# A change to a kernel

A Trainium2 kernel in raw Bass. Each change is traced through the code before it is run; then its result is given, and at the end why.

## The inputs

From the reference program:

~~~python
kernel_name = 'mk_macaron_d2_jaxref_r8_d2c130'
~~~

The reference program's inputs, by name, type and shape:

~~~text
L0_attn_x: float32 [8, 512, 128]
L0_attn_W_in: float32 [400, 128]
L0_attn_conv_w: float32 [384, 4]
L0_attn_conv_b: float32 [384]
L0_attn_A_param: float32 [16]
L0_attn_dt_bias: float32 [16]
L0_attn_W_out: float32 [128, 128]
L0_ffn_w_gate: float32 [8, 128]
L0_ffn_W1: float32 [8, 128, 512]
L0_ffn_b1: float32 [8, 512]
L0_ffn_W2: float32 [8, 512, 128]
L0_ffn_b2: float32 [8, 128]
L1_attn_W_q: float32 [128, 128]
L1_attn_W_k: float32 [128, 128]
L1_attn_W_v: float32 [128, 128]
L1_ffn_wqkv: float32 [2, 128, 1536]
L1_ffn_q_scale: float32 [2, 64]
L1_ffn_k_scale: float32 [2, 64]
L1_ffn_wo: float32 [2, 512, 128]
L1_ffn_ln_g: float32 [2, 128]
L1_ffn_ln_b: float32 [2, 128]
L1_ffn_w1: float32 [2, 128, 682]
L1_ffn_b1: float32 [2, 682]
L1_ffn_w2: float32 [2, 341, 128]
L1_ffn_b2: float32 [2, 128]
~~~

## The kernel

This version passes the check below. Parts that the changes do not touch are left out, as marked.

~~~python
import math
from contextlib import ExitStack
import numpy as np
import concourse.bass as bass
from concourse import mybir
F32 = mybir.dt.float32
F32R = mybir.dt.float32r
BF16 = mybir.dt.bfloat16
ALU = mybir.AluOpType
ACT = mybir.ActivationFunctionType
AX = mybir.AxisListType
P = 128
NB = 8
T = 512
TT = T // P
NE = 8
HC = 4
# ... lines 18 to 20 left out
WIN = 64
NW = T // WIN
HP = 4
NHD = 8
DH = 64
HID = 341
MC = 3
# ... lines 28 to 34 left out
GROUP = 4
# ... lines 36 to 40 left out
ROWS = NE * REGION + P
# ... lines 42 to 50 left out
START = 1
class Phase(ExitStack):
# ... lines 53 to 56 left out
    def sem(self, name):
        self.sems.append(self.nc.alloc_semaphore(name=name))
        return self.sems[-1]
# ... lines 60 to 62 left out
    def block(self):
        engines = (self.nc.tensor, self.nc.scalar, self.nc.vector, self.nc.gpsimd)
        for i, s in enumerate(self.sems):
            engines[i % len(engines)].sem_inc(s, START)
# ... lines 67 to 84 left out
def store_phase(nc, m, out):
    with Phase(nc) as c:
        xout = c.enter_context(nc.sbuf_tensor("out_tokens", [P, NB * TT, P], F32))
        turned = c.sem("out_turned")
        ready = c.sem("out_ready")
# ... lines 90 to 93 left out
        def _(pe):
            for b in range(NB):
                if b >= 2:
                    pe.wait_ge(ready, b - 1)
# ... lines 98 to 102 left out
        def _(act):
            for b in range(NB):
                act.wait_ge(turned, b + 1)
                act.activation(xout[:, b * TT:(b + 1) * TT, :].rearrange("p t d -> p (t d)"),
                               m.ps[:, b % 2, :], ACT.Copy).then_inc(ready, 1)
        @block.sync
        def _(sp):
            for b in range(NB):
                sp.wait_ge(ready, b + 1)
                sp.dma_start(dst[:, b * TT:(b + 1) * TT, :], xout[:, b * TT:(b + 1) * TT, :]).then_inc(written, 16)
            sp.wait_ge(written, 16 * NB)
class Norm:
    def __init__(self, nc, c, m, name, cb, vb, shift=False, switch=False, own=True):
# ... lines 116 to 119 left out
        sem = lambda n: c.sem(f"{name}_{n}")
        self.taken, self.centred, self.squared = sem("taken"), sem("centred"), sem("squared")
        self.varied, self.logged, self.scaled, self.normed = sem("varied"), sem("logged"), sem("scaled"), sem("normed")
        self.zeroed = sem("zeroed")
    def start(self, eng):
        if self.shift:
            eng.memset(self.xs[P // 2:, 0:1], 0.0).then_inc(self.zeroed, 1)
            eng.wait_ge(self.zeroed, START + 1)
    def take(self, eng, n, src, b, after=None):
# ... lines 129 to 164 left out
def moe_phase(nc, m, app, w, route, x_sorted, y_tokens, x_in_hbm, consts):
    XB, UB, GB, YB = 0, [1, 2], [3, 4], [5, 6]
    TURNS, LB, PB, CB, BACK = 4, (4, 7), (5, 6), 6, (7, 0)
    ROUND = RING * GROUP
    NR, ODD = NTILE // ROUND, NTILE % ROUND
    ahead = lambda q, upto: q % GROUP == 1 and (upto == ROUND or q // GROUP + 1 < upto // GROUP)
    PART = 2
    GROUPS = [(0, 1), (1, NH_SEQ), (NH_SEQ, NB)]
# ... lines 173 to 177 left out
    with Phase(nc) as c:
        name = f"moe{app}"
        sb = lambda n, s, d=F32: c.enter_context(nc.sbuf_tensor(f"{name}_{n}", s, d))
        sem = lambda n: c.sem(f"{name}_{n}")
# ... lines 182 to 189 left out
        x_turned, xh_done, split, up_done, biased = (sem(n) for n in ("x_turned", "xh_done", "split", "up_done", "biased"))
# ... lines 191 to 237 left out
        parts = [slice(e, e + PART) for e in range(0, NE, PART)]
        half_of = lambda t, e: t[e.start // (NE // 2)][:, e.start % (NE // 2):e.start % (NE // 2) + e.stop - e.start]
        raw1_of, raw2_of = lambda e: half_of(raw1, e), lambda e: half_of(raw2, e)
        by_tile = lambda lo, hi: slice(lo * TT, hi * TT)
# ... lines 242 to 246 left out
        def _(pe):
# ... lines 248 to 259 left out
            def score(b):
# ... lines 261 to 265 left out
                for t in range(TT):
                    at = (b * TT + t) * NE
                    mm = pe.matmul(m.ps[:, LB[i % len(LB)], at:at + NE], m.x[:, b * T + t * P:b * T + (t + 1) * P], w.gate_c[:],
# ... lines 269 to 283 left out
            def turn_x(i, k):
                pe.wait_ge(x_in[k % RING], START + 16 * GROUP * (i + k // RING + 1))
                pe.wait_ge(split, START + RING * i + k)
# ... lines 287 to 289 left out
            def up(i, q, e):
                if q % GROUP == 0:
                    pe.wait_ge(split, START + RING * i + q // GROUP + 1)
# ... lines 293 to 304 left out
            def down(i, q, e):
# ... lines 306 to 309 left out
                for k in range(HC):
                    at = lambda n: flat[:, bass.ds(e * (HC * 2 * P) + k * 2 * P, n)]
                    pe.matmul(bank[:, :2 * P], gh[:, q % 2, k, :], at(2 * P), start=k == 0, stop=False)
                    mm = pe.matmul(bank[:, :P], gl[:, q % 2, k, :], at(P), start=False, stop=k == HC - 1)
                mm.then_inc(down_done, 1)
            def round_of(i, first=False, upto=ROUND):
                es = held(nc, mybir.EngineType.PE, route.owner, ROUND * i, upto + GROUP, NE - 1)
                for q in range(upto):
                    up(i, q, es[q + GROUP])
                    if ahead(q, upto):
# ... lines 320 to 363 left out
            pe.wait_ge(split, START + NTILE // GROUP)
# ... lines 365 to 372 left out
        def _(act):
# ... lines 374 to 378 left out
            def deviations(b):
                act.wait_ge(meaned, START + b + 1)
                for t in range(TT):
                    at = b * TT + t
                    sq = act.activation(squares[b % NH_SEQ][:, t, :], source(b)[:, t, :], ACT.Square, bias=nmean[:, at:at + 1],
                                        accum_out=spread[:, at:at + 1])
                sq.then_inc(squared, 1)
            def scales(i):
                at = by_tile(*GROUPS[i])
                act.wait_ge(squared, START + GROUPS[i][1])
                act.activation(spread_log[:, at], spread[:, at], ACT.Ln, bias=m.eps[:, 0:1], scale=1.0 / P).then_inc(logged, 1)
                act.wait_ge(logged, START + i + 1)
                act.activation(rstd[:, at], spread_log[:, at], ACT.Exp, scale=-0.5).then_inc(deviated, 1)
# ... lines 392 to 403 left out
            if first:
# ... lines 405 to 410 left out
                act.dma_start(m.before[:], consts["before"]).then_inc(rest_in, 16)
# ... lines 412 to 452 left out
            def round_of(i, first=False, upto=ROUND):
                for q in range(upto):
                    if ahead(q, upto):
# ... lines 456 to 476 left out
        def _(dve):
# ... lines 478 to 483 left out
            def means(b):
                at = by_tile(b, b + 1)
# ... lines 486 to 489 left out
                step(dve.tensor_reduce(sums[:, at], source(b), AX.X, ALU.add))
                dve.tensor_scalar(nmean[:, at], sums[:, at], -1.0 / P, None, ALU.mult).then_inc(meaned, 1)
# ... lines 492 to 502 left out
            def select(i):
                lo, hi = GROUPS[i]
                n = (hi - lo) * TT
                z, v, r, at = gap[:, by_tile(lo, hi), :], vote[:, :n, :], rest[:, :n, :], marked_at[:, :n]
# ... lines 507 to 510 left out
                step(dve.tensor_reduce(at, v, AX.X, ALU.max))
                step(dve.tensor_tensor(won[:, 0], v, wide(at), ALU.is_equal))
# ... lines 513 to 516 left out
                step(dve.tensor_reduce(at, v, AX.X, ALU.max))
                step(dve.tensor_tensor(won[:, 1], v, wide(at), ALU.is_equal))
# ... lines 519 to 532 left out
            def norms(b):
                for t in range(TT):
                    at = b * TT + t
                    xn = dve.tensor_scalar(route.xt[:, 0, b, t, :P], source(b)[:, t, :], nmean[:, at:at + 1], rstd[:, at:at + 1],
                                           ALU.add, ALU.mult)
                xn.then_inc(normed, 1)
            def positions(i):
                lo, hi = GROUPS[i]
                at, filled_to = by_tile(lo, hi), base[:, 0, :]
# ... lines 542 to 546 left out
                step(dve.tensor_tensor(got[:, :, :n, :], picked[:, :, at, :], pos[:, :n, :].unsqueeze(1).to_broadcast([P, TOP, n, NE]),
# ... lines 548 to 559 left out
            def tables():
                flat = lambda t: t[:].rearrange("o h e -> o (h e)")
                tile_no = m.steps[0:1, CAP // P:CAP // P + LATE]
                def sum_to(lo, hi):
                    n = hi - lo
                    step(dve.tensor_tensor(prior[:, lo:hi], m.before[0:1].unsqueeze(1).to_broadcast([1, n, NE, NE]),
# ... lines 566 to 593 left out
                step(dve.tensor_copy(route.rows[:, GROUP:GROUP + EARLY], row[:, 0, :EARLY]), False)
                step(dve.tensor_copy(route.rows[:, GROUP + EARLY:], row[:, 1, :]), False)
# ... lines 596 to 609 left out
            step(dve.memset(route.rows[:, :GROUP], 0), False)
# ... lines 611 to 652 left out
            def keep_x(i, k):
                dve.wait_ge(xh_done, START + RING * i + k + 1)
                dve.tensor_copy(goal[:, bass.ds(ROUND * i + GROUP * k, GROUP)], xs[:, k % RING, :, P]).then_inc(aimed, 1)
                dve.tensor_tensor(xl[:, k % 2, :, :].rearrange("p t d -> p (t d)"), m.ps[:, XB, :],
                                  xh[:, k % 2, :, :].rearrange("p t d -> p (t d)"), ALU.subtract).then_inc(split, 1)
# ... lines 658 to 672 left out
            def round_of(i, first=False, upto=ROUND):
                es = held(nc, mybir.EngineType.DVE, route.owner, ROUND * i, upto + GROUP, NE - 1)
                for q in range(upto):
# ... lines 676 to 678 left out
                    if ahead(q, upto):
# ... lines 680 to 748 left out
        def _(sp):
            def load(n, at):
# ... lines 751 to 756 left out
                for t in range(GROUP):
                    sp.dma_start(xs[:, n % RING, t, :], x_sorted[bass.ds(at[t], P), :]).then_inc(x_in[n % RING], 16)
            def rows_of(n):
                return held(nc, mybir.EngineType.SP, route.rows, GROUP * (n + 1), GROUP, ROWS - P)
# ... lines 761 to 767 left out
            if first:
# ... lines 769 to 771 left out
                for i, e in enumerate(parts):
                    sp.dma_start(raw1_of(e), consts["L0_ffn_W1"][e].rearrange("e d h -> d e h")).then_inc(w1_in[i], 16)
                    for k in range(e.start, e.stop):
                        sp.dma_start(raw2_of(slice(k, k + 1))[:, 0, :, :], consts["L0_ffn_W2"][k].rearrange("(k p) d -> p k d", p=P)).then_inc(w2_in[i], 16)
# ... lines 776 to 780 left out
            at = held(nc, mybir.EngineType.SP, tails, 0, NE, ROWS - P)
            for e in range(NE):
                sp.dma_start(x_sorted[bass.ds(at[e], P), :], m.blank[:]).then_inc(m.tail_out, 16)
# ... lines 784 to 793 left out
def moe_route(nc, c):
# ... lines 795 to 797 left out
    route.owner, route.rows = sb("owner", [1, NTILE + GROUP], mybir.dt.int32), sb("rows", [1, NTILE + GROUP], mybir.dt.int32)
# ... lines 799 to 810 left out
def ssm_phase(nc, m, ins, route):
    with Phase(nc) as c:
        sb = lambda n, s, d=F32: c.enter_context(nc.sbuf_tensor(f"ssm_{n}", s, d))
        sem = lambda n: c.sem(f"ssm_{n}")
# ... lines 815 to 838 left out
        ins_in, zeroed, stepped, conved = sem("ins_in"), sem("zeroed"), sem("stepped"), sem("conv_in")
# ... lines 840 to 849 left out
        def _(sp):
            for t, n in LOADS:
                sp.dma_start(t[:], ins[n]).then_inc(ins_in, 16)
            sp.wait_ge(zeroed, START + 1)
# ... lines 854 to 858 left out
        def _(pool):
            pool.memset(w_dt[:], 0.0).then_inc(zeroed, 1)
            pool.memset(raw[:, :, 0:3], 0.0).then_inc(zeroed, 1)
# ... lines 862 to 928 left out
        def _(act):
# ... lines 930 to 948 left out
            act.wait_ge(zeroed, START + 2)
# ... lines 950 to 965 left out
        def _(dve):
# ... lines 967 to 1022 left out
            dve.sem_inc(cx_done, 1)
# ... lines 1024 to 1080 left out
def gated_weights(nc, c, m):
    ws = []
    sb = lambda n, s, d=F32: c.enter_context(nc.sbuf_tensor(n, s, d))
    m.both_bf, m.masks = sb("both_bf", [P, P], BF16), sb("masks_bf", [P, 2, T], BF16)
    m.tiny, m.unscale = sb("tiny", [P, 1]), sb("unscale", [P, 2])
    for l in range(2):
# ... lines 1087 to 1092 left out
        w.tables = sb(f"tables{l}", [P, TT, 4, DH])
        ws.append(w)
    return ws
def gated_setup_phase(nc, m, ws, ins):
    WAYS, WB = 3, 0
    with Phase(nc) as c:
        sb = lambda n, s, d=F32: c.enter_context(nc.sbuf_tensor(f"last_{n}", s, d))
        sem = lambda n: c.sem(f"last_{n}")
# ... lines 1101 to 1103 left out
        scales, lnw, b1 = sb("qk_scales", [P, 2, 4, DH]), sb("ln_w", [P, 2, 2]), sb("b1_raw", [P, 2, 2 * MC])
# ... lines 1105 to 1110 left out
        def _(sp):
# ... lines 1112 to 1119 left out
            sp.dma_start(raw_masks[:], ins["masks"]).then_inc(extras_in, 16)
# ... lines 1121 to 1128 left out
        def _(pool):
            def weights(l):
# ... lines 1131 to 1135 left out
                pool.tensor_copy(m.masks[:], raw_masks[:])
                pool.wait_ge(rest_in, START + REST)
                pool.tensor_tensor(w.tables[:], w.tables[:], scales[:, l, :, :].unsqueeze(1).to_broadcast([P, TT, 4, DH]),
# ... lines 1139 to 1145 left out
        def _(dve):
# ... lines 1147 to 1154 left out
            for k in range(2):
                for r in range(2):
                    rows = slice(r * WIN, (r + 1) * WIN)
                    dve.tensor_copy(m.both_bf[rows, k * WIN:(k + 1) * WIN], m.ident[rows, rows])
# ... lines 1159 to 1168 left out
            dve.tensor_tensor(w.tables[:], w.tables[:], scales[:, 0, :, :].unsqueeze(1).to_broadcast([P, TT, 4, DH]), ALU.mult).then_inc(steps[0], 1)
# ... lines 1170 to 1175 left out
            split_weights(dve, [(raw1, w.w1h[:], w.w1l[:])], steps[0], done + 2)
        @block.tensor
        def _(pe):
            def bias(l):
                pe.wait_ge(rest_in, START + REST)
                pe.wait_ge(cleared, START + 1)
                pe.wait_ge(raw_in[l], START + 32)
                for i in range(2 * MC):
                    lo = (i // MC) * HID + (i % MC) * MW
                    n = min(MW, HID - (i % MC) * MW)
                    at = l * 2 * MC + i
                    mm = pe.matmul(m.ps[:n, WB, at:at + 1], raw1s[:, l, lo:lo + n], lnw[:, l, 1:2], start=True, stop=True)
                mm.then_inc(biased, 1)
            for lo in range(0, NB, WAYS):
                for b in range(lo, min(lo + WAYS, NB)):
                    lns[b % WAYS].centre(pe, b // WAYS, m.x[:, b * T:(b + 1) * T])
                for b in range(lo, min(lo + WAYS, NB)):
                    lns[b % WAYS].variance(pe, b // WAYS)
            bias(0)
            bias(1)
        @block.scalar
        def _(act):
            act.preload_act_table_set(EXP_LN)
            for lo in range(0, NB, WAYS):
                for b in range(lo, min(lo + WAYS, NB)):
                    lns[b % WAYS].square(act, b // WAYS)
                for b in range(lo, min(lo + WAYS, NB)):
                    lns[b % WAYS].scale(act, b // WAYS)
def macaron_phase(nc, m, app, ws, route):
    A, K, S, O, V, F, G = 0, 1, 2, 4, 5, 6, 7
    NT = T // P
    NI = 2 * NB
    NU = NI * NT
    H2 = 2
    width = [MW, MW, HID - 2 * MW]
    PV_BASE = START + NT
    live = lambda k: not isinstance(k, int) or 0 <= k < NU
    there = lambda j: not isinstance(j, int) or 0 <= j < NI
    with Phase(nc) as c:
        name = f"mac{app}"
        sb = lambda n, s, d=F32: c.enter_context(nc.sbuf_tensor(f"{name}_{n}", s, d))
        sem = lambda n: c.sem(f"{name}_{n}")
        hs = sb("hs", [P, T])
        hh, hl = sb("hh", [P, T], F32R), sb("hl", [P, T], F32R)
        spare = route.pool
        turned = spare[:, :4 * T].rearrange("q (i k t) -> q i k t", i=2, k=2)
        sums, squares = (spare[:, i * T:(i + 2) * T].rearrange("q (k t) -> q k t", k=2) for i in (4, 6))
        ss, rn, rc = sb("ss", [P, 2, NHD]), sb("rn", [P, 2, NHD]), sb("rc", [P, 2, NHD])
        qkn = sb("qkn", [P, 2, 2, T])
        qt, kt = sb("qt", [P, HP, P]), sb("kt", [P, HP, WIN + T])
        v, v_even = sb("v", [P, NT, NHD, DH]), sb("v_even", [P, NT, NHD, DH])
        probs, nmax = sb("probs", [P, H2, HP, P]), sb("nmax", [P, H2, HP])
        psum, prec = sb("psum", [P, H2, HP]), sb("prec", [P, H2, HP])
        pts, ot = sb("pts", [P, H2, T]), sb("ot", [P, HP, P])
        fs, fq, fr, fn = sb("fs", [P, T]), sb("fq", [P, T]), sb("fr", [P, T]), sb("fn", [P, T])
        fh, fl = sb("fh", [P, T], F32R), sb("fl", [P, T], F32R)
        gate = sb("gate", [P, MC, T])
        prod = spare[:, 8 * T:(8 + MC) * T].rearrange("q (i t) -> q i t", i=MC)
        zeroed, blanked = sem("zeroed"), sem("blanked")
        taken, hi_done, split = sem("taken"), sem("hi_done"), sem("split")
        qk_projected, v_projected = sem("qk_projected"), sem("v_projected")
# ... lines 1237 to 1243 stand in the diff
        pv_done, ot_kept, y_done, u_done, v_kept = sem("pv_done"), sem("ot_kept"), sem("y_done"), sem("u_done"), sem("v_kept")
        v_copied = [sem(f"v_copied{t}") for t in range(NT)]
        f_taken, f_centred, f_squared, f_varied = sem("f_taken"), sem("f_centred"), sem("f_squared"), sem("f_varied")
        f_logged, f_scaled, f_normed, f_upped, f_split = sem("f_logged"), sem("f_scaled"), sem("f_normed"), sem("f_upped"), sem("f_split")
        up_done, gelued, gated, down_done, f_added, x_done = (
            sem("up_done"), sem("gelued"), sem("gated"), sem("down_done"), sem("f_added"), sem("x_done"))
        block = c.block()
        V_MOVES = [16 if t == 0 else 32 for t in range(NT)]
        layer = lambda j, lay: j // NB if isinstance(j, int) else lay
        start_of = lambda j, lay: (j - NB * layer(j, lay)) * T
        @block.tensor
        def _(pe):
            def project(k, j, t, lay, which):
                if not live(k):
                    return
                w = ws[layer(j, lay)]
# ... lines 1260 to 1272 stand in the diff
                    pe.wait_ge((qt_kept, kt_kept)[which], START + k - 1)
                mm3(pe, m.ps[:, A + which, :], x, (w.h[:, which, :], w.l[:, which, :])).then_inc(qk_projected, 1)
            def turn_qk(k, t):
                if not live(k):
                    return
                if live(k + 1):
                    pe.wait_ge(rotated, START + k + 2)
                pe.wait_ge(normed, START + k + 1)
                for which, kept, done in ((1, kt_kept, k_turned), (0, qt_kept, q_turned)):
                    if not live(k + 1):
                        pe.wait_ge(kept, START + k)
                    for p in range(HP):
                        tr = pe.transpose(m.ps[:, A + which, p * P:(p + 1) * P], qkn[:, t % 2, which, p * P:(p + 1) * P], m.ident[:])
                    tr.then_inc(done, 1)
# ... lines 1287 to 1301 stand in the diff
                        pe.matmul(m.ps[:WIN, S + r, :], m.both_bf[rows, :WIN], m.masks[rows, 1, :], start=False, stop=True,
                                  skip_group_check=True)
                for p in range(HP):
                    for k in range(2):
                        for r in range(H2):
                            rows = slice(DH * r, DH * r + DH)
                            lo = t * P + k * WIN
                            mm = pe.matmul(m.ps[k * WIN:(k + 1) * WIN, S + r, p * P:(p + 1) * P],
                                           qt[rows, p, k * WIN:(k + 1) * WIN], kt[rows, p, lo:lo + 2 * WIN],
                                           start=False, stop=True, skip_group_check=True)
                mm.then_inc(sim_done, 1)
            def turn_probs(n, r):
                if not live(n):
                    return
                pe.wait_ge(shared[r], START + n + 1)
                for p in range(HP):
                    tr = pe.transpose(m.ps[:, S + r, p * P:(p + 1) * P], probs[:, r, p, :], m.ident[:])
                tr.then_inc(pt_done[r], 1)
            def values(k, j, t):
                if not live(k):
                    return
                pe.wait_ge(v_kept, START + k + 1)
                pe.wait_ge(v_copied[t], START + V_MOVES[t] * (j + 1))
                pe.wait_ge(u_done, START + k)
                for r in range(H2):
                    pe.wait_ge(pt_kept[r], START + k + 1)
                for p in range(HP):
                    for half in range(2):
                        for r in range(H2):
                            cols = slice(p * P + half * WIN, p * P + (half + 1) * WIN)
                            mm = pe.matmul(m.ps[r * DH:(r + 1) * DH, O, cols], (v_even, v)[half][:, t, H2 * p + r, :],
                                           pts[:, r, cols], start=True, stop=True)
                mm.then_inc(pv_done, 1)
            def output(k, j, lay):
                if not live(k):
                    return
                wo = ws[layer(j, lay)].wo
                pe.wait_ge(ot_kept, START + k + 1)
                for p in range(HP):
                    mm = pe.matmul(m.ps[:, O, :P], wo[:, p, :], ot[:, p, :], start=(p == 0), stop=(p == HP - 1))
                mm.then_inc(y_done, 1)
            def centre(j):
                if not there(j):
                    return
                pe.wait_ge(f_taken, START + 2 * (j + 1))
                if there(j - 1):
                    pe.wait_ge(gated, START + MC * (j - 1) + 2)
                pe.matmul(m.ps[:, F, :], m.center[:], fs[:], start=True, stop=True).then_inc(f_centred, 1)
            def variance(j):
                if not there(j):
                    return
                pe.wait_ge(f_squared, START + j + 1)
                pe.wait_ge(gated, START + MC * j)
                pe.matmul(m.ps[:, G, :], m.mean_of[:], fq[:], start=True, stop=True).then_inc(f_varied, 1)
            def up(j, lay, part, i, bank, sem_, count):
                if not there(j):
                    return
                w = ws[layer(j, lay)]
                pe.wait_ge(f_split, START + j + 1)
                pe.wait_ge(sem_, START + count)
                cols = slice(part * HID + i * MW, part * HID + i * MW + width[i])
                mm3(pe, m.ps[:width[i], bank, :], (w.w1h[:, cols], w.w1l[:, cols]), (fh[:], fl[:])).then_inc(up_done, 1)
            def down(j, lay):
                if not there(j):
                    return
                w = ws[layer(j, lay)]
                pe.wait_ge(gated, START + MC * (j + 1))
                if there(j + 1):
                    pe.wait_ge(f_logged, START + j + 2)
                for i in range(MC):
                    mm = pe.matmul(m.ps[:, G, :], w.w2[:width[i], i, :], prod[:width[i], i, :], start=(i == 0), stop=(i == MC - 1))
                mm.then_inc(down_done, 1)
            def item(i, lay=None):
                for t in range(NT):
                    n = i * NT + t
# ... lines 1377 to 1395 stand in the diff
                    if t == 3:
                        up(i - 1, lay, 0, 1, G, gelued, MC * (i - 1) + 2)
                    turn_probs(n, 0)
                    output(n - 1, before[0], lay)
                    if t == 2:
                        up(i - 1, lay, 1, 0, F, f_normed, i)
                        up(i - 1, lay, 1, 1, G, f_added, i - 1)
                        up(i - 1, lay, 1, 2, V, v_kept, min(n + 4, NU) if isinstance(n, int) else n + 4)
            pe.sem_inc(pv_done, PV_BASE - START)
            for i in range(-1, 2):
                item(i)
            with pe.Fori(2, NB - 2) as i:
                item(i, 0)
            for i in range(NB - 2, NB + 2):
                item(i)
            with pe.Fori(NB + 2, NI - 2) as i:
                item(i, 1)
            for i in range(NI - 2, NI + 2):
                item(i)
        @block.scalar
        def _(act):
            def square(k):
                if not live(k):
                    return
                act.wait_ge(qk_projected, START + 2 * k + 2)
                act.wait_ge(ss_done, START + k)
                act.activation(squares[:], m.ps[:, A:A + 2, :], ACT.Square).then_inc(squared, 1)
            def scale(k):
                if not live(k):
                    return
                act.wait_ge(ss_done, START + k + 1)
                act.wait_ge(clipped, START + k)
                act.activation(rn[:], ss[:], ACT.Ln, bias=m.tiny[:, 0:1], scale=SS_SCALE).then_inc(ss_logged, 1)
                act.wait_ge(ss_logged, START + k + 1)
                act.activation(rn[:], rn[:], ACT.Exp, scale=-0.5, bias=m.unscale[:, 1:2]).then_inc(rn_done, 1)
            def keep_v(k, j, t):
                if not live(k):
                    return
                act.wait_ge(v_projected, START + k + 1)
                if live(k - NT):
                    act.wait_ge(pv_done, PV_BASE + k - NT + 1)
                    last, at = (j, t - 3) if t == 3 else (j - 1, t + 1)
                    act.wait_ge(v_copied[at], START + V_MOVES[at] * (last + 1))
                act.activation(v[:, t, :, :].rearrange("q h d -> q (h d)"), m.ps[:, V, :], ACT.Copy).then_inc(v_kept, 1)
            def keep_kt(k, t):
                if not live(k):
                    return
                act.wait_ge(k_turned, START + k + 1)
                if live(k - 3):
                    act.wait_ge(sim_done, START + k - 2)
                act.activation(kt[:, :, WIN + t * P:WIN + (t + 1) * P], m.ps[:, K, :].rearrange("q (p k) -> q p k", k=P),
                               ACT.Copy).then_inc(kt_kept, 1)
            def exps(k, r):
                if not live(k):
                    return
                act.wait_ge(maxed[r], START + k + 1)
                act.wait_ge(recip[r], START + k)
                for p in range(HP):
                    e = act.activation(probs[:, r, p, :], m.ps[:, S + r, p * P:(p + 1) * P], ACT.Exp,
                                       bias=nmax[:, r, p:p + 1], accum_out=psum[:, r, p:p + 1])
                e.then_inc(exped[r], 1)
            def keep_turned(k, r):
                if not live(k):
                    return
                act.wait_ge(pt_done[r], START + k + 1)
                act.wait_ge(pv_done, PV_BASE + k)
                act.activation(pts[:, r, :], m.ps[:, S + r, :], ACT.Copy).then_inc(pt_kept[r], 1)
            def f_square(j):
                if not there(j):
                    return
                act.wait_ge(f_centred, START + j + 1)
                act.wait_ge(f_varied, START + j)
                act.activation(fq[:], m.ps[:, F, :], ACT.Square).then_inc(f_squared, 1)
            def f_log(j):
                if not there(j):
                    return
                act.wait_ge(f_varied, START + j + 1)
                act.wait_ge(f_normed, START + j)
                act.activation(fr[:], m.ps[:, G, :], ACT.Ln, bias=m.eps[:, 0:1]).then_inc(f_logged, 1)
            def f_scale(j):
                if not there(j):
                    return
                act.wait_ge(f_logged, START + j + 1)
                act.activation(fr[:], fr[:], ACT.Exp, scale=-0.5).then_inc(f_scaled, 1)
            def gelu(j, lay, i):
                if not there(j):
                    return
                w = ws[layer(j, lay)]
                act.wait_ge(up_done, START + 2 * MC * j + i + 1)
                act.wait_ge(gated, START + MC * j)
                act.activation(gate[:width[i], i, :], m.ps[:width[i], (F, G, V)[i], :], ACT.Gelu,
                               bias=w.bias[:width[i], MC + i:MC + i + 1]).then_inc(gelued, 1)
            def item(i, lay=None):
                for t in range(NT):
                    n = i * NT + t
                    ahead = (i + (t + 3) // NT, (t + 3) % NT)
                    exps(n, 0)
                    if t == 1:
                        f_square(i - 1)
                    scale(n + 2)
                    square(n + 3)
                    if t == 2 and there(i - 1):
                        act.preload_act_table_set(GELU)
                    keep_turned(n, 1)
                    keep_turned(n, 0)
                    if t == 1:
                        f_log(i - 1)
                    keep_v(n + 3, *ahead)
                    if t == 1:
                        f_scale(i - 1)
                    if t == 2:
                        for k in range(MC):
# ... lines 1508 to 1515 stand in the diff
            with act.Fori(2, NB - 2) as i:
                item(i, 0)
            for i in range(NB - 2, NB + 2):
                item(i)
            with act.Fori(NB + 2, NI - 2) as i:
                item(i, 1)
            for i in range(NI - 2, NI + 2):
                item(i)
        @block.vector
        def _(dve):
            def rotate(k, j, t, lay):
                if not live(k):
                    return
                w = ws[layer(j, lay)]
                dve.wait_ge(squared, START + k + 1)
                dve.wait_ge(added, START + k)
                for i in range(2):
                    q = m.ps[:, A:A + 2, :].rearrange("q k (h s j) -> q k h s j", s=2, j=DH // 2)
                    table = w.tables[:, t, i::2, :].rearrange("q k (s j) -> q k s j", s=2)
                    turn = dve.tensor_tensor(turned[:, i, :, :].rearrange("q k (h s j) -> q k h s j", s=2, j=DH // 2),
                                             q[:, :, :, ::-1, :] if i else q,
                                             table.unsqueeze(2).to_broadcast([P, 2, NHD, 2, DH // 2]), ALU.mult)
                turn.then_inc(rotated, 1)
            def norms(k):
                if not live(k):
                    return
                dve.wait_ge(squared, START + k + 1)
                dve.wait_ge(ss_logged, START + k)
                dve.tensor_reduce(ss[:], squares[:].rearrange("q k (h d) -> q k h d", d=DH), AX.X, ALU.add).then_inc(ss_done, 1)
            def clip(k):
                if not live(k):
                    return
                dve.wait_ge(rn_done, START + k + 1)
                dve.wait_ge(normed, START + k)
                dve.tensor_scalar(rc[:], rn[:], 1e12, None, ALU.min).then_inc(clipped, 1)
            def keep_qt(k):
                if not live(k):
                    return
                dve.wait_ge(q_turned, START + k + 1)
                dve.wait_ge(sim_done, START + k)
                dve.tensor_copy(qt[:].rearrange("q p k -> q (p k)"), m.ps[:, A, :]).then_inc(qt_kept, 1)
            def maxima(k, r):
                if not live(k):
                    return
                dve.wait_ge(sim_done, START + k + 1)
                dve.tensor_reduce(nmax[:, r, :], m.ps[:, S + r, :].rearrange("q (p k) -> q p k", k=P), AX.X, ALU.max,
                                  negate=True).then_inc(maxed[r], 1)
            def reciprocals(k, r):
                if not live(k):
                    return
                dve.wait_ge(exped[r], START + k + 1)
                dve.wait_ge(shared[r], START + k)
                dve.reciprocal(prec[:, r, :], psum[:, r, :]).then_inc(recip[r], 1)
            def keep_out(k):
                if not live(k):
                    return
                dve.wait_ge(pv_done, PV_BASE + k + 1)
                dve.wait_ge(y_done, START + k)
                dve.tensor_copy(ot[:].rearrange("q p k -> q (p k)"), m.ps[:, O, :]).then_inc(ot_kept, 1)
            def add_out(k, j, t, lay):
# ... lines 1576 to 1607 left out
                dve.wait_ge(down_done, START + j + 1)
                dve.scalar_tensor_tensor(out=m.u[:, cols], in0=m.ps[:, G, :], scalar=ws[l].b2[:, 0:1], in1=m.u[:, cols],
                                         op0=ALU.add, op1=ALU.add).then_inc(f_added, 1)
                if l == 1:
                    dve.wait_ge(f_added, START + j + 1)
                    dve.scalar_tensor_tensor(out=m.x[:, cols], in0=m.u[:, cols], scalar=0.5, in1=m.x[:, cols],
                                             op0=ALU.mult, op1=ALU.add).then_inc(x_done, 1)
            def item(i, lay=None):
                for t in range(NT):
                    n = i * NT + t
                    before = (i, t - 1) if t else (i - 1, NT - 1)
                    ahead = (i + (t + 3) // NT, (t + 3) % NT)
                    maxima(n, 0)
                    keep_qt(n + 1)
                    norms(n + 2)
                    reciprocals(n, 1)
                    if t == 0:
                        product(i - 2, lay, 2)
                    if t == 1:
                        product(i - 2, lay, 1)
                    if t == 2:
                        f_norm(i - 1)
                    if t == 3:
                        product(i - 1, lay, 0)
                    reciprocals(n, 0)
                    if t == 2:
                        f_upper(i - 1)
                        f_add(i - 2, lay)
                    keep_out(n - 1)
                    clip(n + 2)
                    rotate(n + 3, *ahead, lay)
                    add_out(n - 1, *before, lay)
                    maxima(n + 1, 1)
            dve.memset(v_even[:P // 2, 0, :, :], 0.0).then_inc(zeroed, 1)
            dve.memset(kt[:, :, :WIN], 0.0).then_inc(zeroed, 1)
            for i in range(-1, 2):
                item(i)
            with dve.Fori(2, NB - 2) as i:
                item(i, 0)
            for i in range(NB - 2, NB + 2):
                item(i)
            with dve.Fori(NB + 2, NI - 2) as i:
                item(i, 1)
            for i in range(NI - 2, NI + 2):
                item(i)
        @block.gpsimd
        def _(pool):
            def shifted(dst, sem_, j, lay):
                cols = start_of(j, lay)
                pool.tensor_copy(dst[:P // 2, :], m.u[:P // 2, bass.ds(cols, T)]).then_inc(sem_, 1)
                pool.tensor_copy(dst[P // 2:, 1:], m.u[P // 2:, bass.ds(cols, T - 1)]).then_inc(sem_, 1)
            def take(j, lay):
                if not there(j):
                    return
                pool.wait_ge(split, START + 2 * j)
                if layer(j, lay) == 1:
                    pool.wait_ge(f_added, START + j - NB + 1)
                shifted(hs, taken, j, lay)
                pool.wait_ge(taken, START + 2 * (j + 1))
            def await_upper(j, s):
                if not there(j):
# ... lines 1669 to 1675 stand in the diff
                cols = slice(s * H2 * P, (s + 1) * H2 * P)
                pool.tensor_copy(hh[:, cols], hs[:, cols]).then_inc(hi_done, 1)
            def lower(j, s):
                if not there(j):
                    return
                cols = slice(s * H2 * P, (s + 1) * H2 * P)
                pool.wait_ge(hi_done, START + 2 * j + s + 1)
                pool.tensor_tensor(hl[:, cols], hs[:, cols], hh[:, cols], ALU.subtract).then_inc(split, 1)
            def f_lower(j):
                if not there(j):
                    return
                pool.wait_ge(f_upped, START + j + 1)
                pool.wait_ge(f_normed, START + j + 1)
                pool.tensor_tensor(fl[:], fn[:], fh[:], ALU.subtract).then_inc(f_split, 1)
            def f_take(j, lay):
                if not there(j):
                    return
                pool.wait_ge(u_done, START + NT * (j + 1))
                pool.wait_ge(f_centred, START + j)
                shifted(fs, f_taken, j, lay)
                pool.wait_ge(f_taken, START + 2 * (j + 1))
            def add(k):
                if not live(k):
                    return
                pool.wait_ge(rotated, START + k + 1)
                pool.wait_ge(normed, START + k)
                pool.tensor_tensor(sums[:], turned[:, 0, :, :], turned[:, 1, :, :], ALU.add).then_inc(added, 1)
            def norm(k, t):
                if not live(k):
                    return
                pool.wait_ge(clipped, START + k + 1)
                pool.wait_ge(added, START + k + 1)
                if live(k - 2):
                    pool.wait_ge(q_turned, START + k - 1)
                    pool.wait_ge(k_turned, START + k - 1)
                pool.tensor_tensor(qkn[:, t % 2, :, :].rearrange("q k (h d) -> q k h d", d=DH),
                                   sums[:].rearrange("q k (h d) -> q k h d", d=DH),
                                   rc[:].unsqueeze(3).to_broadcast([P, 2, NHD, DH]), ALU.mult).then_inc(normed, 1)
            def share(k, r):
                if not live(k):
                    return
                pool.wait_ge(recip[r], START + k + 1)
                pool.tensor_tensor(probs[:, r, :, :], probs[:, r, :, :], prec[:, r, :].unsqueeze(2).to_broadcast([P, HP, P]),
                                   ALU.mult).then_inc(shared[r], 1)
            def settle(n):
                if live(n):
                    pool.wait_ge(shared[0], START + n + 1)
                if live(n + 2):
                    pool.wait_ge(added, START + n + 3)
                    pool.wait_ge(normed, START + n + 3)
            def item(i, lay=None):
                for t in range(NT):
                    n = i * NT + t
                    if t == 2:
                        upper(i + 1, 1)
                    share(n, 1)
                    if t == 3:
                        await_upper(i + 2, 0)
                    share(n, 0)
                    if t == 0:
                        lower(i + 1, 0)
# ... lines 1737 to 1741 left out
                    norm(n + 2, (t + 2) % NT)
                    if t == 0 and there(i - 1):
                        settle(n)
                        if there(i + 1):
                            pool.wait_ge(split, START + 2 * (i + 1) + 1)
# ... lines 1747 to 1769 left out
        def _(sp):
            def even(j, t):
                k = j * NT + t
                sp.wait_ge(v_kept, START + k + 1)
                sp.wait_ge(pv_done, PV_BASE + k - NT + 1)
# ... lines 1775 to 1777 left out
            sp.wait_ge(zeroed, START + 2)
            with sp.Fori(0, NI) as j:
                for t in range(NT):
                    even(j, t)
            for t in range(NT):
                sp.wait_ge(v_copied[t], START + V_MOVES[t] * NI)
def global_phase(nc, m, ins):
    with Phase(nc) as c:
        sb = lambda n, s, d=F32: c.enter_context(nc.sbuf_tensor(f"glob_{n}", s, d))
        sem = lambda n: c.sem(f"glob_{n}")
# ... lines 1788 to 1794 left out
        w_in, steps, hi_done, split, projected = sem("w_in"), sem("steps"), sem("hi_done"), sem("split"), sem("projected")
# ... lines 1796 to 1798 left out
        Q, K, V, SS = 2, 3, 4, 5
# ... lines 1800 to 1809 left out
        def _(pe):
# ... lines 1811 to 1813 left out
            with pe.Fori(0, NB) as b:
                ln.variance(pe, b + 1)
                pe.wait_ge(split, START + b + 1)
# ... lines 1817 to 1855 left out
        def _(dve):
            def halves(n):
# ... lines 1858 to 1861 left out
                dve.tensor_tensor(xl[:], ln.out[:], xh[:], ALU.subtract).then_inc(split, 1)
# ... lines 1863 to 1867 left out
            with dve.Fori(0, NB) as b:
                dve.wait_ge(split, START + b + 1)
# ... lines 1870 to 1887 left out
def constants():
# ... lines 1889 to 1897 left out
    k["before"] = np.tile((e[None, :] < e[:, None]).astype(np.float32), (P, 1, 1))
# ... lines 1899 to 1912 left out
    q, key = np.arange(WIN)[:, None], np.arange(2 * WIN)[None, :]
    later = np.where((key <= q + WIN) & (key >= q), 0.0, MASKED)
    first = np.where((key >= q) & (key < WIN), MASKED, 0.0)
    k["masks"] = np.tile(np.stack([later, first], 1), (P // WIN, 1, HP)).astype(np.float32)
    f32 = np.float32
    half = np.arange(0, DH, 2, dtype=f32)
    inv = (1.0 / (f32(10000.0) ** (half / f32(DH)))).astype(f32)
    t = np.arange(T, dtype=f32)
    freqs = (t[:, None] * inv[None, :]).astype(f32)
    base = (half + f32(0.4 * DH)) / f32(1.4 * DH)
    power = (t - T // 2) / f32(WIN // 2)
# ... lines 1924 to 1929 left out
    k["rotary"] = np.ascontiguousarray(np.stack(tab, 1).reshape(TT, P, 4, DH).transpose(1, 0, 2, 3).astype(f32))
    return k
def build(nc, ins, out):
    with ExitStack() as c:
# ... lines 1934 to 1937 left out
        m.eps, m.before = sb("eps", [P, 1]), sb("before", [P, NE, NE])
        m.ps = c.enter_context(nc.psum_tensor("banks", [P, 8, T], F32))
# ... lines 1940 to 1962 left out
def arrays(inp):
# ... lines 1964 to 1980 left out
    other = np.roll(np.arange(DH), DH // 2)
# ... lines 1982 to 1992 left out
USED = ["L0_attn_x", "L0_ffn_W1", "L0_ffn_W2", "gate_t", "b1_flat", "b2_flat", "before", "base0", "steps", "ids", "order", "low", "ident", "center",
        "ssm_w_in", "ssm_w_dt", "ssm_w_dtx", "ssm_w_out", "ssm_conv_w", "ssm_conv_b", "ssm_a", "ssm_dt_b",
        "spread_p", "gather_p", "spread_h", "chunk_mask", "masks", "rotary", "b2_gated", "qk_scales", "ln_w", "b1_gated", "qkv_global",
# ... lines 1996 to 2008 left out
~~~

## The check

Each version is built for the chip and then run in the instruction-level simulator with its race detector on. The run must end, and the outputs must be finite and agree with the reference within bounds. A version can fail by a data race, a semaphore race, a deadlock, NaN or inf, wrong values, a read of memory that it has not written, or a refusal by the build. The simulator fills memory that was never written with NaN and refuses most reads of bytes that still belong to an earlier tile.

## Change 1, to the kernel above

~~~diff
--- before.py
+++ after.py
@@ -1237,7 +1237,7 @@
         rotated, squared, added = sem("rotated"), sem("squared"), sem("added")
         ss_done, ss_logged, rn_done, clipped, normed = sem("ss_done"), sem("ss_logged"), sem("rn_done"), sem("clipped"), sem("normed")
         q_turned, k_turned, qt_kept, kt_kept = sem("q_turned"), sem("k_turned"), sem("qt_kept"), sem("kt_kept")
-        sim_done, maxed = sem("sim_done"), [sem(f"maxed{r}") for r in range(H2)]
+        ready, sim_done, maxed = sem("ready"), sem("sim_done"), [sem(f"maxed{r}") for r in range(H2)]
         exped, recip = [sem(f"exped{r}") for r in range(H2)], [sem(f"recip{r}") for r in range(H2)]
         shared = [sem(f"shared{r}") for r in range(H2)]
         pt_done, pt_kept = [sem(f"pt_done{r}") for r in range(H2)], [sem(f"pt_kept{r}") for r in range(H2)]
@@ -1260,13 +1260,13 @@
                 cols = slice(t * P, (t + 1) * P)
                 x = hh[:, cols], hl[:, cols]
                 if which == 2:
+                    if t % 2 == 0:
+                        pe.wait_ge(split, START + 2 * j + t // 2 + 1)
                     pe.wait_ge(v_kept, START + k)
                     if t == 2 and there(j - 2):
                         pe.wait_ge(gelued, START + MC * (j - 1))
                     mm3(pe, m.ps[:, V, :], x, (w.h[:, 2, :], w.l[:, 2, :])).then_inc(v_projected, 1)
                     return
-                if which == 1 and t % 2 == 0:
-                    pe.wait_ge(split, START + 2 * j + t // 2 + 1)
                 if isinstance(k, int) and k == 1:
                     pe.wait_ge(rotated, START + 1)
                 if live(k - 2):
@@ -1287,15 +1287,18 @@
             def sims(n, t):
                 if not live(n):
                     return
+                pe.wait_ge(zeroed, START + 2)
                 if live(n - 1):
                     for r in range(H2):
                         pe.wait_ge(pt_kept[r], START + n)
                 pe.wait_ge(qt_kept, START + n + 1)
                 pe.wait_ge(kt_kept, START + n + 1)
-                pe.wait_ge(zeroed, START + 2)
-                for r in range(H2):
-                    rows = slice(DH * r, DH * r + DH)
-                    pe.matmul(m.ps[:, S + r, :], m.both_bf[rows, :], m.masks[rows, 0, :], start=True, stop=True)
+                if t == 0:
+                    pe.sem_inc(ready, 1)
+                for k in range(2):
+                    for r in range(H2):
+                        rows, at = slice(DH * r, DH * r + DH), slice(k * WIN, (k + 1) * WIN)
+                        pe.matmul(m.ps[at, S + r, :], m.both_bf[rows, at], m.masks[rows, 0, :], start=True, stop=True)
                 if t == 0:
                     for r in range(H2):
                         rows = slice(DH * r, DH * r + DH)
@@ -1377,19 +1380,19 @@
                     before = (i, t - 1) if t else (i - 1, NT - 1)
                     ahead = (i + (t + 3) // NT, (t + 3) % NT)
                     sims(n, t)
+                    values(n - 1, *before)
                     turn_qk(n + 1, (t + 1) % NT)
                     if t == 0:
                         up(i - 2, lay, 0, 2, F, gated, MC * (i - 2) + 1)
                     if t == 2:
                         down(i - 2, lay)
-                    values(n - 1, *before)
-                    project(n + 3, *ahead, lay, 1)
+                    project(n + 3, *ahead, lay, 2)
                     if t == 1:
                         centre(i - 1)
                     if t == 3:
                         up(i - 1, lay, 0, 0, F, gelued, MC * (i - 1) + 1)
+                    project(n + 3, *ahead, lay, 1)
                     project(n + 3, *ahead, lay, 0)
-                    project(n + 3, *ahead, lay, 2)
                     turn_probs(n, 1)
                     if t == 1:
                         variance(i - 1)
@@ -1508,8 +1511,8 @@
                             gelu(i - 1, lay, k)
                         if there(i - 1):
                             act.preload_act_table_set(EXP_LN)
+                    exps(n + 1, 1)
                     keep_kt(n + 2, (t + 2) % NT)
-                    exps(n + 1, 1)
             act.preload_act_table_set(EXP_LN)
             for i in range(-1, 2):
                 item(i)
@@ -1669,7 +1672,7 @@
                     return
                 pool.wait_ge(taken, START + 2 * (j + 1))
                 if there(j - 1):
-                    pool.wait_ge(v_projected, START + NT * (j - 1) + 2 * (s + 1))
+                    pool.wait_ge(qk_projected, START + 2 * (NT * (j - 1) + 2 * (s + 1)))
             def upper(j, s):
                 if not there(j):
                     return
~~~

### Trace

1. The hunks, in order:
- A semaphore `ready` is allocated.
- In `project`, the `split` wait moves from the `which == 1` branch to the `which == 2` branch.
- In `sims`, the `zeroed` wait comes first, a bare `pe.sem_inc(ready, 1)` is added at t == 0, and the mask matmul into banks S+r (2, 3) becomes two 64-partition matmuls per bank.
- In PE `item`, `values(n-1)` (bank O = 4) moves ahead of `turn_qk(n+1)`, and the projections run V, K, Q instead of K, Q, V.
- In ACT `item`, `exps(n+1, 1)` goes before `keep_kt(n+2)`.
- In Pool `await_upper`, the wait on `v_projected` becomes one on `qk_projected` with a doubled count.

2. `ready`: can a wait be met by the wrong increment? No printed line of this phase waits on it. PE adds one per item at t == 0, 16 in all, over START. `START` comes from `engines[i % len(engines)].sem_inc(s, START)`; inserting a name shifts which engine starts each later semaphore, but the waits count from START whoever gives it. The body of `block` after that loop and the clearing at exit are left out. Existing bare increments, such as `pe.sem_inc(pv_done, PV_BASE - START)`, have the same form, and here there is no waiter to race. The increment is sequencer-only and no completion signal, which would matter only to a waiter. The total number of semaphores cannot be formed from the printed lines; growth is one.

3. Mask matmuls: do both halves get the right rows? `both_bf[rows, k * WIN:(k + 1) * WIN]` is copied from `m.ident[rows, rows]`, a 64x64 identity for each r and k. The new stationary operand is [64, 64] and the moving one [64, 512], with output `m.ps[at, S + r, :]` at partition 0 or 64. Each output partition gets mask row r*64 + its offset, as the full matmul gave. Contraction and output shapes agree and 512 fp32 is one bank.

4. Does the second `start=True` destroy the first half? The Trainium skill's page "PSUM — Partial Sum Buffer" says that a first matmul clears bits over the bank times the quadrants written. k = 0 covers quadrants 0-1, k = 1 covers 2-3, so they are disjoint. The t == 0 addition then lands on `[:WIN]`, and the score matmuls with start=False add in both halves. Different row tiles never share a bank, since r selects both the rows and bank S+r. Closed.

5. The `zeroed` wait is still before the first read of `kt[:, :, :WIN]`. DVE issues both memsets before its first `item`, so moving the wait up cannot block anything DVE needs from PE. Overwriting banks S+r is still behind `pt_kept[r] >= START + n`, which follows the reads by `keep_turned(n-1, r)`.

6. `project` reads of hh and hl: for tile k the V projection is now the first reader and holds the `split` wait, count START + 2j + t//2 + 1. Tile 0 waits START+1; tile 2 waits START+2; tiles 1 and 3 follow on the same queue. K and Q come after V, so the moved wait covers all three. Bank reuse for A and K still has `rotated` at k == 1 and `kept(k-2)` beyond. For bank V, `v_kept >= START + k` remains, and at t == 2 `gelued` also remains.

7. Pool overwriting hh: does `START + 2 * (NT * (j - 1) + 2 * (s + 1))` count the last reader? `qk_projected` rises twice per tile. For j = 1, s = 0 it requires 4 over START: K and Q of tiles 0 and 1. For s = 1 it requires 8, tiles 0 to 3. For j = 15, s = 1 it requires 2*(56+4) = 120, tiles through 59. Q is now the last projection of each tile and matmuls complete in order, as the Trainium skill's page "TensorE: Matmul & The Clock Gate" states, so V and K have finished too. With the old order this count would have left V open; the reordering closes it. `lower` follows through `hi_done`. Some callers are left out, but the condition's meaning is the same as before.

8. Can `values(n-1)` ahead of `turn_qk(n+1)` form a cycle? It waits for `v_kept` n, `v_copied[t]`, `u_done >= START + n - 1`, and `pt_kept` n. The last was already demanded by `sims(n)`. `u_done` needs `add_out(n-2)`, in DVE step n-1, after `output(n-2)` in PE step n-1. Before it in DVE, `rotate(n+2)` needs projections of PE step n-1, and `clip(n+1)` needs ACT `scale(n+1)` of step n-1. None needs `turn_qk(n+1)`. For n = 1, `values(0)` needs no `u_done` beyond START, and `v_copied[0]` depends on tile 0's V and no other tile's, besides `zeroed` and the bare increment of `pv_done` at PE's start. For n = 64, `values(63)` follows the skipped `sims(64)`, but its own `pt_kept` waits remain.

9. ACT: `exps(n+1, 1)` waits for `maxed[1]` n+2, hence `sims(n+1)`, the first entry of PE step n+1. That needs `kt_kept` n+2, from `keep_kt(n+1)` in ACT step n-1, and `qt_kept` n+2 from DVE step n. The delayed `keep_kt(n+2)` is therefore not its own prerequisite. Does the rest of PE step n need it? `project(n+3, 1)` waits `kt_kept >= START + n + 2`, meaning `keep_kt(n+1)`; `turn_qk(n+1)` in the tail asks less. First trip: in n = -1, `exps(0, 1)` needs `keep_kt(0)` of n = -2, present in item(-1). Last: `exps(63, 1)` at n = 62 needs `keep_kt(63)` at n = 61. No cycle.

10. But `keep_kt(n+1)` itself sits after `exps(n, 1)` in ACT step n-1, and PE step n waits for it in `project(n+3, 1)`. `sims(n)` and `turn_qk(n+1)` both come earlier in that PE step, so both predecessors are available. Likewise `qt_kept` n+2 comes from `keep_qt(n+1)`, after `maxima(n, 0)`. Closed.

11. Does `exps(n+1, 1)` overwrite probs too early? `keep_turned(n, 1)` waited `pt_done[1]` n+1 earlier on ACT, after the transpose read probs. `recip[1] >= START + n + 1` protects psum, and `maxed[1]` supplies nmax. The new place keeps all of them.

12. V first in step n: `v_kept >= START + n + 3` is `keep_v(n+2)`, ACT step n-1, before that step's `exps(n, 1)`. Its `pv_done` count is satisfied by `values(n-2)` in PE step n-1. At n = 4i+3 the `gelued` wait asks for gelu(i-1), issued in ACT step 4i+2. No wait reaches forward.

13. The forecast is a pass. The riskiest new access is Pool's overwrite of hh under `qk_projected`; the Q projection coming last, with two increments per tile, closes it. Remaining doubt lies in the unseen semaphore handling around the unwaited `ready`.

Verdict before the run: it passes the check (chance of passing: 88 in 100).

### Result

The version passed the check.

## Why change 1 passed

A near version read memory that it had not written, or went out of bounds:

~~~text
RuntimeError: Attempt to read data for sbuf tensor mac0_hh (id: 175) accessed memory that's potentially conflicting with
  - last_ln0_sq (line 117, 
~~~

From that version to this one:

~~~diff
--- before.py
+++ after.py
@@ -1261,4 +1261,6 @@
                 x = hh[:, cols], hl[:, cols]
                 if which == 2:
+                    if t % 2 == 0:
+                        pe.wait_ge(split, START + 2 * j + t // 2 + 1)
                     pe.wait_ge(v_kept, START + k)
                     if t == 2 and there(j - 2):
@@ -1266,6 +1268,4 @@
                     mm3(pe, m.ps[:, V, :], x, (w.h[:, 2, :], w.l[:, 2, :])).then_inc(v_projected, 1)
                     return
-                if which == 1 and t % 2 == 0:
-                    pe.wait_ge(split, START + 2 * j + t // 2 + 1)
                 if isinstance(k, int) and k == 1:
                     pe.wait_ge(rotated, START + 1)
@@ -1673,5 +1673,5 @@
                 pool.wait_ge(taken, START + 2 * (j + 1))
                 if there(j - 1):
-                    pool.wait_ge(v_projected, START + NT * (j - 1) + 2 * (s + 1))
+                    pool.wait_ge(qk_projected, START + 2 * (NT * (j - 1) + 2 * (s + 1)))
             def upper(j, s):
                 if not there(j):
~~~

The riskiest spot is the handover of `hh` and `hl` between Pool and PE, because `project(n + 3, *ahead, lay, 2)` is now the first projection of a tile instead of the last. Two edits belong to that reordering.

First, the `split` wait stands in the `which == 2` branch, so the V matmul, the tile's first reader, waits until Pool's `lower` has written the half. Tile 0 needs START + 1, tile 2 needs START + 2; K and Q follow on the same queue.

The near version kept that wait under `which == 1`. Its V matmul for tile 0 then had only `v_kept >= START`, already met, before reading `hh`. The message names a read of `mac0_hh` whose bytes still conflict with `last_ln0_sq`, a tensor of the earlier gated setup phase: a read before Pool's first write. The deciding rule, that such a read is refused, comes from the message and the stated check.

Second, Pool's overwrite now waits on `qk_projected`, which rises twice a tile, with the count doubled. With Q issued last and matmuls completing in order, as the skill's TensorE page says, that count also covers V. The near version's wait on `v_projected` does not by itself cover the K and Q reads of the last tile of a half. Other waits on Pool, such as the one in `share`, may cover them; its run stopped on the earlier fault, so no run shows whether this edit was needed.

On a chip. No chip run of this version is shown, and a pass in the simulator leaves that open.

The trace in hindsight. The forecast was right. Step 6 decided it: V is now the first reader and holds the `split` wait, the line whose absence stopped the near version. Step 7 closed the opposite direction; its counts 4, 8 and 120 over START recompute correctly, 120 reaching through tile 59. Step 7 leaned on callers of Pool's `await_upper` that are left out, and steps 2 and 13 left open how the unseen semaphore code treats the unwaited `ready`; the pass settles that for the build and the simulator only.

To carry over. When matmuls that read one buffer are reordered, check that the wait on its writer stands before the new first reader, and that the overwriter's waits cover the new last reader.
